# A change to a kernel

A Trainium2 kernel in raw Bass for eight cores. Each change is traced through the code before it is run; then its result is given, and at the end why.

## The inputs

From the reference program:

~~~python
kernel_name = 'mk_seq_preln_d2_jaxref_1024_3ebe4b'
~~~

The reference program's inputs, by name, type and shape, before any split over the cores:

~~~text
L0_attn_x: float32 [8, 2048, 1024]
L0_attn_norm_scale: float32 [1024]
L0_attn_w_in: float32 [1024, 4256]
L0_attn_conv_weight: float32 [4, 2048]
L0_attn_conv_bias: float32 [2048]
L0_attn_A_log: float32 [32]
L0_attn_dt_bias: float32 [32]
L0_attn_w_out: float32 [2048, 1024]
L0_ffn_W1: float32 [4096, 1024]
L0_ffn_b1: float32 [4096]
L0_ffn_W2: float32 [1024, 4096]
L0_ffn_b2: float32 [1024]
L1_attn_Wq: float32 [1024, 1024]
L1_attn_Wk: float32 [1024, 1024]
L1_attn_Wv: float32 [1024, 1024]
L1_attn_Wg: float32 [1024, 1024]
L1_attn_bg: float32 [1024]
L1_attn_Wo: float32 [1024, 1024]
L1_ffn_w_gate: int32 [3072, 1024]
L1_ffn_w_up: int32 [3072, 1024]
L1_ffn_w_down: int32 [1024, 3072]
~~~

## The kernel

This version passes the check below. Parts that the changes do not touch are left out, as marked.

~~~python
from contextlib import ExitStack
import numpy as np
import concourse.bass as bass
import concourse.mybir as mybir
from concourse.bass_utils import run_bass_kernel_spmd
from concourse.alu_op_type import AluOpType as ALU
F32 = mybir.dt.float32
BF16 = mybir.dt.bfloat16
I32 = mybir.dt.int32
AF = mybir.ActivationFunctionType
AX = mybir.AxisListType
D = 1024
T = 2048
DI = 2048
NH = 32
KC = 8
TILE = 512
PHASES = "ABCD"
class Scope:
    def __init__(self, nc, main, prefix):
        self.nc, self.main, self.prefix = nc, main, prefix
        self.stack = ExitStack()
    def sb(self, name, shape, dtype):
        return self.stack.enter_context(self.nc.sbuf_tensor(self.prefix + name, shape, dtype))
    def ps(self, name, shape, dtype):
        return self.stack.enter_context(self.nc.psum_tensor(self.prefix + name, shape, dtype))
    def sems(self, names):
        return {n: self.main.enter_context(self.nc.semaphore(self.prefix + n)) for n in names.split()}
    def close(self):
        self.stack.close()
def phase_A(nc, main, G):
    ntiles = T // TILE
    NQ = 4
    NG = 6
    NS = 8
    NU = 50
    P = Scope(nc, main, "pA_")
    xr, sid, sidb = G["xr"], G["sid"], G["sidb"]
    def ext(name, shape):
        return nc.dram_tensor(name, shape, F32, kind="ExternalInput").ap()
    W = ext("A_W", [NU, 128, 1024])
# ... lines 42 to 50 left out
    wt = nc.dram_tensor("A_wt_scr", [NU, 128, 1024 + 32], BF16).ap()[:, :, 0:1024]
    xn = G["xn0"]
    U = Scope(nc, main, "pAx_")
# ... lines 54 to 60 left out
    sbm = [P.sb(f"sbm{i}", [128, TILE + 4], BF16) for i in range(4)]
    halo = P.sb("halo", [128, 64], BF16)
# ... lines 63 to 77 left out
    BT = P.sb("BT", [128, 256], BF16)
# ... lines 79 to 92 left out
    CE = [P.sb(f"CE{i}", [128, TILE], BF16) for i in range(4)]
    eb = [P.sb(f"eb{i}", [128, TILE], F32) for i in range(2)]
    cvt = eb
    U = Scope(nc, main, "pAu_")
# ... lines 97 to 99 left out
    U = Scope(nc, main, "pAv_")
    xq = [U.sb(f"xq{i}", [128, TILE], BF16) for i in range(4)]
    t1 = [U.sb(f"t1_{i}", [128, TILE], F32) for i in range(2)]
    rms, var = t1
    U.close()
    eps = G["eps"]
    onesD = G["onesD"]
    U = Scope(nc, main, "pAp_")
    bank = [U.ps(f"bank{i}", [128, 512], F32) for i in range(8)]
    U.close()
    U = Scope(nc, main, "pAq_")
    bankb = [U.ps(f"bankb{i}", [128, 1024], BF16) for i in range(8)]
    U.close()
    stat = bank[6:8]
    expb = (bank[0], bank[5])
    gate_first = (3, 4, 5, 0, 2, 3)
    S = P.sems("d_ini d_late d_x0 d_x0b d_x1 d_x2 d_x3 d_c0 d_c1 d_c2 d_c3 d_c4 d_c5 d_c6 d_w0 d_w1 d_w2 d_w3 d_w4 d_w5 d_w6 d_w7 "
               "d_L v_sel v_ini a_eA v_eA a_xq p_st a_ln v_ln v_xn g_res "
               "p_pj a_pj a_cx v_cv a_cv a_dt v_dt p_ms v_ms a_bt p_gt a_gt p_hT v_X v_X2 p_sU v_st a_sb g_dec "
               "d_s0 d_s1 a_ws p_E a_E v_M p_y a_y g_CE v_yg p_w p_o v_o")
    G["ring"] = [S["d_w%d" % k] for k in range(NS)], 16 * NU * ntiles // NS
    def load_piece(e, k):
        if k >= 2:
            e.wait_ge(S["a_ws"], k - 1)
        e.dma_start(ws[k % 2][:], G["B_piece"](k)).then_inc(S["d_s%d" % (k % 2)], 16)
    FIRST, CONV, SCAN = (0, 6, 26, 45), (0, 4, 3, 3), (0, 10, 10, 10)
    AFTER_SCAN = {38: 0, 40: 1, 44: 2, 46: 3, 48: 4, 49: 5}
    def x_tile(i, c):
        return xr[:, c * T + i * TILE:c * T + (i + 1) * TILE]
    CASTS = (0, 2, 6, 10, 18, 24, 34)
    def nth_E(m):
        return 4 + m + max(0, min((m - 1) // 2, 12))
    def nth_eL(p):
        return p if p < 4 else 7 + 3 * (p - 4)
    def out_bank(i, dm):
        return bank[(10 + dm) % 6] if dm < 6 or i == ntiles - 1 else bank[dm]
    def unit_used(n):
        i, u = divmod(n, NU)
        if u < 18:
            return S["p_pj"], 18 * i + u + 1
        if u < 34:
            return S["p_gt"], 16 * i + u - 17
        return S["p_o" if u % 2 else "p_w"], 8 * i + (u - 34) // 2 + 1
    def bcast(ap, shape, axis):
        return ap.unsqueeze(axis).broadcast_to(shape)
    def sp(e):
        xv = xr[:].rearrange("p (c t) -> p c t", c=KC)
        xi = G["x_in"].rearrange("(c p) t -> p c t", p=128)
        e.dma_start(xv[:, 0:4, 0:TILE], xi[:, 0:4, 0:TILE]).then_inc(S["d_x0"], 16)
        e.dma_start(xv[:, 4:8, 0:TILE], xi[:, 4:8, 0:TILE]).then_inc(S["d_x0b"], 16)
        for i in range(ntiles):
            for u in range(NU):
# ... lines 152 to 154 left out
                if u == 18:
# ... lines 156 to 160 left out
                    for l in range(2):
                        for q in range(NQ):
                            e.dma_start(Rh[64 + 2 * q + l:65 + 2 * q + l, :].rearrange("l (h t) -> l h t", h=NH),
                                        Lst[32 * l:32 * l + 32, q * 128:(q + 1) * 128]).then_inc(S["d_L"], 16)
                if u == 24 and i + 1 < ntiles:
                    e.dma_start(xv[:, :, (i + 1) * TILE:(i + 2) * TILE],
# ... lines 167 to 179 left out
    def norm_sums(e, i, j):
        n = 16 * i + j
        if n >= 4:
            e.wait_ge(S["p_st"], n - 3)
        e.activation(xq[n % 4][:], x_tile(i % ntiles, j // 2), AF.Square if j % 2 else AF.Copy).then_inc(S["a_xq"], 1)
    def norm_scales(e, i):
        b = 6 * i
        e.wait_ge(S["p_st"], 16 * i + 15)
        if i > 0:
            e.wait_ge(S["g_res"], 24 * i)
            e.wait_ge(S["v_xn"], 16 * i)
        e.activation(mean[:], stat[0][:, 0:TILE], AF.Copy).then_inc(S["a_ln"], 1)
        e.wait_ge(S["a_ln"], b + 1)
        e.activation(rms[:], mean[:], AF.Square).then_inc(S["a_ln"], 1)
        e.wait_ge(S["v_ln"], 4 * i + 1)
        e.activation(rstd[:], var[:], AF.Ln, bias=eps[:, 0:1]).then_inc(S["a_ln"], 1)
        e.wait_ge(S["a_ln"], b + 3)
        e.activation(rstd[:], rstd[:], AF.Exp, scale=-0.5).then_inc(S["a_ln"], 1)
        e.wait_ge(S["v_ln"], 4 * i + 3)
        e.activation(var[:], var[:], AF.Ln, bias=epsr[:, 0:1]).then_inc(S["a_ln"], 1)
        e.wait_ge(S["a_ln"], b + 5)
        e.activation(var[:], var[:], AF.Exp, scale=-0.5).then_inc(S["a_ln"], 1)
    def plain_scales(e, a):
        n = ntiles + a
        b = 6 * ntiles + 3 * a
        e.wait_ge(S["p_st"], 16 * n + 15)
        e.wait_ge(S["v_xn"], 16 * n)
        e.wait_ge(S["g_res"], 24 * ntiles)
        e.activation(rms[:], stat[0][:, 0:TILE], AF.Square).then_inc(S["a_ln"], 1)
        e.wait_ge(S["v_ln"], 4 * ntiles + a + 1)
        e.activation(rstd[:], var[:], AF.Ln, bias=eps[:, 0:1]).then_inc(S["a_ln"], 1)
        e.wait_ge(S["a_ln"], b + 2)
        e.activation(rstd[:], rstd[:], AF.Exp, scale=-0.5).then_inc(S["a_ln"], 1)
    def sum_piece(e, k):
        e.wait_ge(S["d_s%d" % (k % 2)], 16 * (k // 2 + 1))
        e.activation(ws[k % 2][:], ws[k % 2][:], AF.Abs,
                     accum_out=G["acc"][:, k:k + 1]).then_inc(S["a_ws"], 1)
    def conv_silu(e, i, c):
        n = 16 * i + c
        e.wait_ge(S["v_cv"], 5 * n + 4)
        if i > 0 and c == 0:
            e.wait_ge(S["p_o"], 8 * i)
        e.activation(hb[:, c * TILE:(c + 1) * TILE], cvt[n % 2][:], AF.Silu).then_inc(S["a_cv"], 1)
    def gate_silu(e, i, j):
        n = 16 * i + j
        r = gate_first[j] if j < NG else (j - NG) % 6
        e.wait_ge(S["p_gt"], n + 1)
        if n >= NG:
            e.wait_ge(S["v_yg"], n - NG + 1)
        e.activation(sg[n % NG][:], bank[r][:, 0:TILE], AF.Silu).then_inc(S["a_gt"], 1)
    def exp_L(e, i, p):
        n = 16 * i + p
        e.wait_ge(S["p_E"], 48 * i + nth_eL(p) + 1)
        if n >= 2:
            e.wait_ge(S["g_CE"], n - 1)
        e.activation(eb[n % 2][:], expb[nth_eL(p) % 2][:, 0:TILE], AF.Exp, scale=-1.0).then_inc(S["a_E"], 1)
    def y_out(e, i, b):
        q, k = divmod(b, 4)
        e.wait_ge(S["p_y"], 32 * i + 2 * b + 2)
        dst = hb[:].rearrange("p (j t) -> p j t", j=16)[:, 4 * k:4 * k + 4, q * 128:(q + 1) * 128]
        e.activation(dst, bank[2 + b % 2][:, 0:TILE].rearrange("p (j t) -> p j t", j=4),
                     AF.Copy).then_inc(S["a_y"], 1)
    def state_cast(e, i, q):
        n = 4 * i + q
        e.wait_ge(S["v_st"], 2 * n + 2)
        if n >= 1:
            e.wait_ge(S["p_y"], 8 * n)
        dst = stateb[(n + 1) % 2][:].rearrange("p (j f c) -> p j f c", j=16, f=2)
        src = state[:].rearrange("p (j c) -> p j c", j=16)
        for half in range(2):
            r = slice(64 * half, 64 * half + 64)
            e.activation(dst[r, :, half, :], src[r], AF.Copy).then_inc(S["a_sb"], 1)
    def act(e):
        e.dma_start(scw[:], convT).then_inc(S["d_ini"], 16)
# ... lines 254 to 258 left out
        e.dma_start(shalf[:], halfs).then_inc(S["d_ini"], 16)
        e.wait_ge(S["v_ini"], 1)
        e.wait_ge(S["d_x0"], 16)
        for j in range(16):
# ... lines 263 to 266 left out
        e.wait_ge(S["d_ini"], 112)
        e.activation(negA[:], salog[:], AF.Exp).then_inc(S["a_eA"], 1)
        for i in range(ntiles):
            e.wait_ge(S["p_pj"], 18 * i + 1)
# ... lines 271 to 275 left out
            e.wait_ge(S["a_pj"], 18 * i + 1)
            e.activation(R1[:], R0[:], AF.Abs, bias=sdtb[:, 0:1]).then_inc(S["a_dt"], 1)
            e.wait_ge(S["a_dt"], 7 * i + 2)
            e.activation(R1[:], R1[:], AF.Exp, scale=-1.0).then_inc(S["a_dt"], 1)
            e.wait_ge(S["a_dt"], 7 * i + 3)
            e.activation(R1[:], R1[:], AF.Ln, bias=1.0).then_inc(S["a_dt"], 1)
            e.wait_ge(S["p_pj"], 18 * i + 2)
            if i > 0:
                e.wait_ge(S["g_CE"], 16 * i)
            e.activation(C2[:], bank[1][:, 0:TILE], AF.Copy).then_inc(S["a_pj"], 1)
            for c in range(16):
                n = 16 * i + c
                src = bank[(2 + c) % 6]
                e.wait_ge(S["p_pj"], 18 * i + 3 + c)
                if n >= 4:
                    e.wait_ge(S["v_cv"], 5 * (n - 3))
                e.activation(sbm[n % 4][:, 3:3 + TILE], src[:, 0:TILE], AF.Copy).then_inc(S["a_cx"], 1)
                if n >= 2:
                    e.wait_ge(S["a_cv"], n - 1)
                e.activation(cvt[n % 2][:], src[:, 0:TILE], AF.Identity, scale=scw[:, 4 * c + 3:4 * c + 4],
                             bias=scb[:, c:c + 1]).then_inc(S["a_pj"], 1)
                if c == 1:
                    e.wait_ge(S["v_dt"], 10 * i + 7)
                    if i > 0:
                        e.wait_ge(S["p_E"], 48 * i)
                        e.wait_ge(S["d_L"], 128 * i)
                    e.activation(Lst[0:32, :], R2[:], AF.Copy, scale=-1.0).then_inc(S["a_dt"], 1)
                    e.activation(R1[:], R2[:], AF.Exp).then_inc(S["a_dt"], 1)
                if c == 2:
                    e.wait_ge(S["v_dt"], 10 * i + 9)
                    e.activation(R3[:], R3[:], AF.Exp).then_inc(S["a_dt"], 1)
# ... lines 307 to 350 left out
    def norm_dve(e, i):
        b = 4 * i
        e.wait_ge(S["p_st"], 16 * i + 16)
        e.wait_ge(S["a_ln"], 6 * i + 2)
        e.tensor_tensor(var[:], stat[1][:, 0:TILE], rms[:], ALU.subtract).then_inc(S["v_ln"], 1)
        e.wait_ge(S["a_ln"], 6 * i + 4)
        e.tensor_tensor(rms[:], rstd[:], rstd[:], ALU.mult).then_inc(S["v_ln"], 1)
        e.wait_ge(S["v_ln"], b + 2)
        e.tensor_tensor(var[:], rms[:], var[:], ALU.mult).then_inc(S["v_ln"], 1)
        e.wait_ge(S["a_ln"], 6 * i + 6)
        e.tensor_tensor(stat[1][:, 0:TILE], rstd[:], var[:], ALU.mult).then_inc(S["v_ln"], 1)
        if i > 0:
            e.wait_ge(S["p_gt"], 16 * i)
    def norm_chunk(e, i, c):
        n = 16 * i + 2 * c
        e.tensor_tensor(t1[c % 2][:], x_tile(i, c), stat[0][:, 0:TILE], ALU.subtract).then_inc(S["v_xn"], 1)
        if c == 0:
            e.wait_ge(S["v_ln"], 4 * i + 4)
        e.wait_ge(S["v_xn"], n + 1)
        e.scalar_tensor_tensor(xn[:, c * TILE:(c + 1) * TILE], t1[c % 2][:], snsc[:, c:c + 1], stat[1][:, 0:TILE],
                               ALU.mult, ALU.mult).then_inc(S["v_xn"], 1)
    def plain_dve(e, a, dst):
        n = ntiles + a
        b = 6 * ntiles + 3 * a
        e.wait_ge(S["p_st"], 16 * n + 16)
        e.wait_ge(S["a_ln"], b + 1)
        e.tensor_tensor(var[:], stat[1][:, 0:TILE], rms[:], ALU.subtract).then_inc(S["v_ln"], 1)
        e.wait_ge(S["p_gt"], 16 * ntiles)
        e.wait_ge(S["a_ln"], b + 3)
        for c in range(KC):
            e.tensor_tensor(t1[c % 2][:], x_tile(a, c), stat[0][:, 0:TILE], ALU.subtract).then_inc(S["v_xn"], 1)
            e.wait_ge(S["v_xn"], 16 * n + 2 * c + 1)
            e.tensor_tensor(dst[:, c * TILE:(c + 1) * TILE], t1[c % 2][:], rstd[:], ALU.mult).then_inc(S["v_xn"], 1)
    def add_out(e, i, dm):
        if dm == 0:
            e.wait_ge(S["g_res"], 24 * (i + 1))
        e.wait_ge(S["p_o"], 8 * i + dm + 1)
        e.tensor_tensor(x_tile(i, dm), x_tile(i, dm), out_bank(i, dm)[:, 0:TILE], ALU.add).then_inc(S["v_o"], 1)
# ... lines 389 to 401 left out
                                 zero32[:, 0:1], ALU.mult, ALU.add).then_inc(S["v_dt"], 1)
    def dt_second(e, i):
        e.wait_ge(S["a_dt"], 7 * i + 5)
        e.wait_ge(S["v_dt"], 10 * i + 7)
        e.scalar_tensor_tensor(Lst[32:64, :], R2[:], -1.0, Lst[0:32, :], ALU.mult,
                               ALU.subtract).then_inc(S["v_dt"], 1)
        L4 = R2[:].rearrange("p (q t) -> p q t", q=NQ)
        e.tensor_tensor(R3[:].rearrange("p (q t) -> p q t", q=NQ), L4[:, :, 127:128].broadcast_to([NH, NQ, 128]),
                        L4, ALU.subtract).then_inc(S["v_dt"], 1)
        e.wait_ge(S["a_dt"], 7 * i + 6)
        e4 = R1[:].rearrange("p (q t) -> p q t", q=NQ)
        e.tensor_tensor(eLd[:].rearrange("p (q j) -> p q j", q=NQ), bcast(spick[:], [NH, NQ, 16], 1),
                        e4[:, :, 127:128].broadcast_to([NH, NQ, 16]), ALU.mult).then_inc(S["v_dt"], 1)
    def conv(e, i, c):
        n = 16 * i + c
        b = 5 * n
        src = sbm[n % 4]
        hal = halo[:, 4 * c:4 * c + 3]
        e.tensor_copy(src[:, 0:3], hal).then_inc(S["v_cv"], 1)
        e.wait_ge(S["a_cx"], n + 1)
        e.wait_ge(S["a_pj"], 18 * i + 3 + c)
        for k in range(3):
            e.wait_ge(S["v_cv"], b + 1 + k)
            e.scalar_tensor_tensor(cvt[n % 2][:], src[:, k:k + TILE], scw[:, 4 * c + k:4 * c + k + 1], cvt[n % 2][:],
                                   ALU.mult, ALU.add).then_inc(S["v_cv"], 1)
        e.tensor_copy(hal, src[:, TILE:TILE + 3]).then_inc(S["v_cv"], 1)
    def hT(q, hh):
        return bankb[3 if q == 0 and hh == 1 else 4][:].rearrange("p (j f c) -> p j f c", j=8, f=2)
    def x_out_of_psum(e, i, q, hh):
        n = 4 * i + q
        if hh == 0 and n >= 2:
            e.wait_ge(S["p_y"], 8 * (n - 1))
        e.wait_ge(S["p_hT"], 2 * n + hh + 1)
        xv = Xd[n % 2][:].rearrange("p (j k c) -> p j k c", j=16, k=3)
        dt = msb[:, q * 32 + 16 * hh:q * 32 + 16 * hh + 16].rearrange("p (j f) -> p j f", f=2)
        e.tensor_tensor(xv[:, 8 * hh:8 * hh + 8, 0:3:2, :], hT(q, hh),
                        bcast(dt, [128, 8, 2, 64], 3), ALU.mult).then_inc(S["v_X"], 1)
    def x_decayed(e, i, q, hh):
        n = 4 * i + q
        if hh == 0 and n >= 1:
            e.wait_ge(S["p_sU"], n)
        ed = msb[:, 128 + q * 32 + 16 * hh:128 + q * 32 + 16 * hh + 16].rearrange("p (j f) -> p j f", f=2)
        e.tensor_tensor(X2[:, 1024 * hh:1024 * hh + 1024].rearrange("p (j f c) -> p j f c", j=8, f=2), hT(q, hh),
                        bcast(ed, [128, 8, 2, 64], 3), ALU.mult).then_inc(S["v_X2"], 1)
    def dve(e):
# ... lines 447 to 453 left out
        e.memset(stateb[0][:], 0.0)
        e.memset(stateb[1][:], 0.0).then_inc(S["v_ini"], 1)
        for l in range(2):
            r = slice(32 * l, 32 * l + 32)
            e.tensor_copy(Rh[r, :].rearrange("k (h t) -> k h t", h=NH),
                          bcast(sid[r, r], [32, NH, 128], 2)).then_inc(S["v_sel"], 1)
        e.wait_ge(S["d_ini"], 112)
        e.wait_ge(S["v_ini"], 1)
        norm_dve(e, 0)
        for c in range(KC):
            norm_chunk(e, 0, c)
        e.wait_ge(S["a_eA"], 1)
        e.tensor_scalar(negA[:], negA[:], -1.0, None, ALU.mult, ALU.bypass).then_inc(S["v_eA"], 1)
        e.wait_ge(S["v_eA"], 1)
        for i in range(ntiles):
            dt_first(e, i)
# ... lines 470 to 507 left out
                hj = hb[:, j * TILE:(j + 1) * TILE]
                e.tensor_tensor(hj, hj, sg[(16 * i + j) % NG][:], ALU.mult).then_inc(S["v_yg"], 1)
            if i + 1 < ntiles:
                norm_dve(e, i + 1)
                for c in range(KC):
                    norm_chunk(e, i + 1, c)
                    if c >= 5:
                        add_out(e, i, c - 5)
            else:
                plain_dve(e, 0, xn)
                for dm in range(4):
                    add_out(e, i, dm)
                plain_dve(e, 1, xn1)
            for dm in range(3 if i + 1 < ntiles else 4, KC):
                add_out(e, i, dm)
    def pool(e):
        e.dma_start(wt[0:2], W[0:2]).then_inc(S["d_c0"], 16)
        e.wait_ge(S["d_x0b"], 16)
        e.dma_start(wt[2:6], W[2:6]).then_inc(S["d_c1"], 16)
        e.dma_start(wt[6:10], W[6:10]).then_inc(S["d_c2"], 16)
        e.dma_start(Lst[64:72, :], lrow).then_inc(S["d_late"], 16)
        e.dma_start(slate[:], late).then_inc(S["d_late"], 16)
        e.dma_start(wt[10:18], W[10:18]).then_inc(S["d_c3"], 16)
        for i in range(ntiles):
            for c in range(KC):
                b = 24 * i + 3 * c
                tmp = ptmp[c % 2]
                if c == 0:
                    e.wait_ge(S["a_ln"], 6 * i + 4)
                e.tensor_tensor(tmp[:], x_tile(i, c), mean[:], ALU.subtract).then_inc(S["g_res"], 1)
                e.wait_ge(S["g_res"], b + 1)
                e.tensor_tensor(tmp[:], tmp[:], rstd[:], ALU.mult).then_inc(S["g_res"], 1)
                e.wait_ge(S["g_res"], b + 2)
                e.wait_ge(S["v_xn"], 16 * i + 2 * c + 1)
                e.tensor_tensor(x_tile(i, c), x_tile(i, c), tmp[:], ALU.add).then_inc(S["g_res"], 1)
            if i == 0:
                e.dma_start(wt[18:24], W[18:24]).then_inc(S["d_c4"], 16)
            e.wait_ge(S["a_pj"], 18 * i + 2)
            for pc in range(16):
                m = 16 * i + pc
                q = pc // 4
                n = 4 * i + q
                if pc % 4 == 2:
                    e.wait_ge(S["v_ms"], 2 * i + 1)
                    if n >= 1:
                        e.wait_ge(S["v_st"], 2 * n)
                        e.wait_ge(S["a_sb"], 2 * n)
                    sv = state[:].rearrange("p (j c) -> p j c", j=16)
                    e.tensor_tensor(sv, sv, bcast(msb[:, 256 + 16 * q:272 + 16 * q], [128, 16, 64], 2),
                                    ALU.mult).then_inc(S["g_dec"], 1)
                e.wait_ge(S["a_E"], 48 * i + nth_eL(pc) + 1)
                if m >= 4:
                    e.wait_ge(S["p_y"], 2 * m - 6)
                e.tensor_tensor(CE[m % 4][:].rearrange("p (j t) -> p j t", j=4),
                                eb[m % 2][:].rearrange("p (j t) -> p j t", j=4),
                                bcast(C2[:, q * 128:(q + 1) * 128], [128, 4, 128], 1),
                                ALU.mult).then_inc(S["g_CE"], 1)
                if i == 0 and pc == 0:
                    e.dma_start(wt[24:34], W[24:34]).then_inc(S["d_c5"], 16)
                if i == 0 and pc == 4:
                    e.dma_start(wt[34:50], W[34:50]).then_inc(S["d_c6"], 16)
    def norm_pe(e, i, j):
        e.wait_ge(S["a_xq"], 16 * i + j + 1)
        e.matmul(stat[j % 2][:, 0:TILE], onesD[:], xq[(16 * i + j) % 4][:], start=(j < 2),
                 stop=(j >= 14)).then_inc(S["p_st"], 1)
    def project(e, i, u, dst):
        n = NU * i + u
        e.wait_ge(S["d_w%d" % (n % NS)], 16 * (n // NS + 1))
        for k in range(KC):
            op = e.matmul(dst[:, 0:TILE], ring[n % NS][:, k * 128:(k + 1) * 128], xn[:, k * TILE:(k + 1) * TILE],
                          start=(k == 0), stop=(k == KC - 1))
        return op
    def exp_free(e, i, s):
        if s >= 2:
            e.wait_ge(S["a_E"], 48 * i + s - 1)
    def exponents(e, i, m):
        q, g = divmod(m, 8)
        s = nth_E(m)
        exp_free(e, i, s)
        e.matmul(expb[s % 2][:, 0:TILE], Lst[:, q * 128:(q + 1) * 128], Rh[:, g * 512:(g + 1) * 512],
                 start=True, stop=False)
        e.matmul(expb[s % 2][:, 0:TILE], sidb[:], slate[:], start=False, stop=True).then_inc(S["p_E"], 1)
    def rows_L(e, i, p):
        q, b = divmod(p, 4)
        s = nth_eL(p)
        exp_free(e, i, s)
        for k in range(4):
            j = 4 * b + k
            op = e.matmul(expb[s % 2][:, k * 128:(k + 1) * 128], Rh[0:64, j * 256 + 64:j * 256 + 192],
                          Lst[0:64, q * 128:(q + 1) * 128], start=True, stop=True)
        op.then_inc(S["p_E"], 1)
    def transposes(e, i, q, hh):
        n = 2 * (4 * i + q) + hh
        if q > 0:
            e.wait_ge(S["v_X"], n)
            e.wait_ge(S["v_X2"], n)
        for c in range(8):
            op = e.transpose(bankb[3 if q == 0 and hh == 1 else 4][:, c * 128:(c + 1) * 128],
                             hb[:, (8 * hh + c) * TILE + q * 128:(8 * hh + c) * TILE + (q + 1) * 128], sidb[:])
        op.then_inc(S["p_hT"], 1)
    def pe(e):
        id32 = sid[0:32, 0:32]
        e.wait_ge(S["v_ini"], 1)
        for j in range(16):
            norm_pe(e, 0, j)
        for i in range(ntiles):
            e.wait_ge(S["v_xn"], 16 * (i + 1))
            for u in range(18):
                if u >= 6:
# ... lines 617 to 649 left out
            if i == 0:
                e.wait_ge(S["v_sel"], 2)
                e.wait_ge(S["d_late"], 32)
            for p in range(4):
                rows_L(e, i, p)
            e.wait_ge(S["d_L"], 128 * (i + 1))
            for m in range(32):
                q, g = divmod(m, 8)
# ... lines 658 to 680 left out
                for k in range(2):
# ... lines 682 to 684 left out
                    M = Mb[m % 4]
# ... lines 686 to 717 left out
            for dm in range(KC):
                if i + 1 == ntiles and dm == 4:
                    e.wait_ge(S["v_xn"], 16 * (ntiles + 1))
                    for j in range(16):
                        norm_pe(e, ntiles + 1, j)
                if dm < 6:
                    e.wait_ge(S["a_gt"], 16 * i + 11 + dm)
                elif i + 1 < ntiles:
                    e.wait_ge(S["v_xn"], 16 * (i + 2))
                else:
                    e.wait_ge(S["v_o"], 8 * i + dm - 5)
# ... lines 729 to 740 left out
def norm_tensors(P, G):
    return dict(onesD=G["onesD"], eps=G["eps"], xq=P.sb("xq", [128, 16 * TILE], BF16),
                m2=P.sb("m2", [128, TILE], F32), var=P.sb("var", [128, TILE], F32),
                rstd=P.sb("rstd", [128, TILE], F32), t1=[P.sb(f"t1_{i}", [128, TILE], F32) for i in range(2)])
def norm_cast(e, S, i, j, xr, L, tile=None):
    tile = i if tile is None else tile
    if j == 0 and i > 0:
        e.wait_ge(S["p_st"], 2 * i)
    c = j // 2
    e.activation(L["xq"][:, j * TILE:(j + 1) * TILE], xr[:, c * T + tile * TILE:c * T + (tile + 1) * TILE],
                 AF.Square if j % 2 else AF.Copy).then_inc(S["a_xq"], 1)
def norm_pe(e, S, i, L):
    for half in range(2):
        if half == 0 and i > 0:
            e.wait_ge(S["v_xn"], 16 * i)
        for c in range(KC):
            e.wait_ge(S["a_xq"], 16 * i + 2 * c + half + 1)
            op = e.matmul(L["stat"][half][:, 0:TILE], L["onesD"][:],
                          L["xq"][:, (2 * c + half) * TILE:(2 * c + half + 1) * TILE],
                          start=(c == 0), stop=(c == KC - 1))
        op.then_inc(S["p_st"], 1)
def norm_act(e, S, i, L):
    e.wait_ge(S["p_st"], 2 * i + 1)
    if i > 0:
        e.wait_ge(S["v_var"], i)
    e.activation(L["m2"][:], L["stat"][0][:, 0:TILE], AF.Square).then_inc(S["a_m2"], 1)
    e.wait_ge(S["v_var"], i + 1)
    if i > 0:
        e.wait_ge(S["v_xn"], 16 * i)
    e.activation(L["rstd"][:], L["var"][:], AF.Ln, bias=L["eps"][:, 0:1]).then_inc(S["a_rs"], 1)
    e.wait_ge(S["a_rs"], 2 * i + 1)
    e.activation(L["rstd"][:], L["rstd"][:], AF.Exp, scale=-0.5).then_inc(S["a_rs"], 1)
def norm_dve(e, S, i, xr, L, xn, free, tile=None):
    tile = i if tile is None else tile
    e.wait_ge(S["p_st"], 2 * i + 2)
    e.wait_ge(S["a_m2"], i + 1)
    if i > 0:
        e.wait_ge(S["a_rs"], 2 * i - 1)
    e.tensor_tensor(L["var"][:], L["stat"][1][:, 0:TILE], L["m2"][:], ALU.subtract).then_inc(S["v_var"], 1)
    for c in range(KC):
        xc = xr[:, c * T + tile * TILE:c * T + (tile + 1) * TILE]
        n = 16 * i + 2 * c
        e.tensor_tensor(L["t1"][c % 2][:], xc, L["stat"][0][:, 0:TILE], ALU.subtract).then_inc(S["v_xn"], 1)
        if c == 0:
            e.wait_ge(S["a_rs"], 2 * i + 2)
            if free is not None:
                e.wait_ge(*free)
        e.wait_ge(S["v_xn"], n + 1)
        e.tensor_tensor(xn[:, c * TILE:(c + 1) * TILE], L["t1"][c % 2][:], L["rstd"][:],
                        ALU.mult).then_inc(S["v_xn"], 1)
def phase_B(nc, main, G, before):
    ntiles = T // TILE
    FF = 4096
    NFC = FF // 128
    NS = 8
    NW = 6
    LEAD = 6
    P = Scope(nc, main, "pB_")
    xr = G["xr"]
    b1T = nc.dram_tensor("B_b1T", [128, NFC], F32, kind="ExternalInput").ap()
    b2T = nc.dram_tensor("B_b2T", [128, KC], F32, kind="ExternalInput").ap()
    wt = nc.dram_tensor("B_wt_scr", [32, 128, 2048], BF16).ap()
    P.sb("xn1", [128, KC * TILE], BF16)
    xn = [G["xn0"], G["xn1"]]
    L = norm_tensors(P, G)
# ... lines 806 to 816 left out
    S = P.sems("d_ini d_s0 d_s1 d_s2 d_s3 d_s4 d_s5 d_t0 d_t1 d_t2 d_t3 d_t4 d_t5 d_t6 d_t7 "
               "v_ini v_sc p_sc a_sg v_tn a_xq p_st a_m2 v_var a_rs v_xn p_h a_h p_o v_o")
    d_w, w0 = G["ring"]
    def place(r):
        return ("up", "down")[r // 8 % 2], r // 16, r % 8
    def piece(m):
        kind, h, k = place(m // 2)
        unit = 8 * h + k if kind == "up" else 16 + 2 * k + h
        return G["B_piece"](2 * unit + m % 2)
    def bound(m):
        w = 0 if place(m // 2)[0] == "up" else 1
        return thr[:, w:w + 1]
    def unit_used(n):
        p, r = divmod(n, 32)
        kind, h, k = place(r)
        if kind == "up":
            return S["p_h"], 64 * p + 32 * h + 4 * k + 4
        return S["p_o"], 32 * p + 16 * h + 2 * k + 2
    def load_unit(e, n):
        e.wait_ge(*unit_used(n - NS))
        e.wait_ge(S["d_t%d" % (n % NS)], 64)
        e.dma_start(ring[n % NS][:], wt[n % 32]).then_inc(d_w[n % NS], 16)
    def store_unit(e, n):
        e.wait_ge(S["v_tn"], 2 * n + 2)
        e.dma_start(wt[n], ring[n % NS][:]).then_inc(S["d_t%d" % (n % NS)], 16)
    def bank_free(e, g):
        if g >= 6:
            b, r = divmod(g - 6, 48)
            if r < 32:
                e.wait_ge(S["a_h"], 32 * b + r + 1)
            else:
                e.wait_ge(S["v_o"], 16 * b + r - 32 + 1)
# ... lines 849 to 863 left out
    def signs(e, n):
        for m in (2 * n, 2 * n + 1):
            e.wait_ge(S["d_s%d" % (m % NW)], 16 * (m // NW + 1))
            if m >= 3:
                e.wait_ge(S["v_tn"], m - 2)
            e.activation(wsg[m % 3][:], ws[m % NW][:], AF.Sign, bias=bound(m)).then_inc(S["a_sg"], 1)
    def norm_tile(e, n):
        for j in range(16):
            norm_cast(e, S, n, j, xr, L, (n + 2) % 4)
        norm_act(e, S, n, L)
# ... lines 874 to 896 left out
    def pool(e):
        for sem, v in before:
            e.wait_ge(sem, v)
        for w in range(5):
            e.wait_ge(S["p_h"], (66, 74, 82, 98, 106)[w])
            G["cast_C"](e, w)
    def ternary(e, n):
        if n >= NS:
            e.wait_ge(*unit_used(n - NS))
            e.wait_ge(S["d_t%d" % (n % NS)], 16 * (n // NS))
        for m in (2 * n, 2 * n + 1):
            e.wait_ge(S["a_sg"], m + 1)
            e.scalar_tensor_tensor(ring[n % NS][:, (m % 2) * 1024:(m % 2 + 1) * 1024], ws[m % NW][:], bound(m),
                                   wsg[m % 3][:], ALU.is_gt, ALU.min).then_inc(S["v_tn"], 1)
    def add_down(e, p, r):
# ... lines 912 to 914 left out
        for a in range(2):
# ... lines 916 to 920 left out
            if h == 0:
                e.scalar_tensor_tensor(xc, src, sb2[:, k:k + 1], xc, ALU.add, ALU.add).then_inc(S["v_o"], 1)
            else:
                e.tensor_tensor(xc, xc, src, ALU.add).then_inc(S["v_o"], 1)
    def dve(e):
        for sem, v in before:
            e.wait_ge(sem, v)
        e.memset(onesf[:], 1.0).then_inc(S["v_ini"], 1)
        e.reduce_sum(tot[:], G["acc"][:].rearrange("p (w m) -> p w m", w=2), axis=AX.X).then_inc(S["v_sc"], 1)
        e.wait_ge(S["p_sc"], 1)
# ... lines 931 to 950 left out
    def unit_there(e, n):
        if n < 32:
            e.wait_ge(S["v_tn"], 2 * n + 2)
        else:
            e.wait_ge(d_w[n % NS], w0 + 16 * (n // NS - 3))
    def pe(e):
        for sem, v in before:
            e.wait_ge(sem, v)
        e.wait_ge(S["v_ini"], 1)
        e.wait_ge(S["v_sc"], 1)
        e.matmul(pkm[0][:, 0:2], onesf[:], tot[:], start=True, stop=True).then_inc(S["p_sc"], 1)
        e.wait_ge(S["v_sc"], 2)
        for p in range(2):
            for r in range(32):
# ... lines 965 to 968 left out
                if kind == "up":
                    for g in range(4 * k, 4 * k + 4):
                        b, a = g // 2 % 2, g % 2
                        if p == 1 and r == 0 and b == 0:
                            e.wait_ge(S["v_xn"], 16 * (a + 1))
                        bank_free(e, base + g)
                        for c in range(KC):
# ... lines 976 to 997 left out
def phase_C(nc, main, G, before):
    ntiles = T // TILE
    P = Scope(nc, main, "pC_")
    xr, onesD, eps = G["xr"], G["onesD"], G["eps"]
    W = G["cws"]
    cast = G["S_cast"]
    bgT = nc.dram_tensor("C_bgT", [128, KC], F32, kind="ExternalInput").ap()
# ... lines 1005 to 1010 left out
    KS = P.sb("KS", [128, D], BF16)
# ... lines 1012 to 1018 left out
    U = Scope(nc, main, "pCu_")
    Wk = U.sb("Wk", [128, KC * D], BF16)
    U.close()
    Z = Scope(nc, main, "pCv_")
    zs = Z.sb("zs", [128, KC * TILE], F32)
    U = Scope(nc, main, "pCw_")
# ... lines 1025 to 1027 left out
    U = Scope(nc, main, "pCx_")
# ... lines 1029 to 1034 left out
    S = P.sems("d_bg d_k0 d_k1 d_v0 d_v1 d_q d_g d_o v_ini a_xq p_st a_ln v_ln v_xn "
               "p_kv v_k1 a_k v_k a_v p_acc a_kv p_q v_q1 a_q v_q p_den v_den a_z p_g a_g v_zg p_num v_o2 p_w v_w")
    def x_tile(i, c):
        return xr[:, c * T + i * TILE:c * T + (i + 1) * TILE]
    def xs(i, k):
        if i == 0:
            return xn0[:, k * TILE:(k + 1) * TILE]
        return xn[:, (i * KC + k) * TILE:(i * KC + k + 1) * TILE]
    def half_of(w, h):
        return w[:, 4096 * h:4096 * h + 4096]
    def block(w, k, fc):
        o = (fc // 4) * 4096 + k * 512 + (fc % 4) * 128
        return w[:, o:o + 128]
# ... lines 1048 to 1067 left out
    def norm_sums(e, i, j):
        n = 16 * (i - 1) + j
        if n >= 8:
            e.wait_ge(S["p_st"], n - 7)
        e.activation(xq[n % 8][:], x_tile(i, j // 2), AF.Square if j % 2 else AF.Copy).then_inc(S["a_xq"], 1)
    def norm_scales(e, i):
        e.wait_ge(S["p_st"], 16 * i)
        if i > 1:
            e.wait_ge(S["v_xn"], 16 * (i - 1))
        e.activation(mean[:], stat[0][:, 0:TILE], AF.Copy).then_inc(S["a_ln"], 1)
        e.wait_ge(S["a_ln"], 4 * i - 3)
        e.activation(rstd[:], mean[:], AF.Square).then_inc(S["a_ln"], 1)
        e.wait_ge(S["v_ln"], i)
        e.activation(rstd[:], var[:], AF.Ln, bias=eps[:, 0:1]).then_inc(S["a_ln"], 1)
        e.wait_ge(S["a_ln"], 4 * i - 1)
        e.activation(rstd[:], rstd[:], AF.Exp, scale=-0.5).then_inc(S["a_ln"], 1)
    def act(e):
        for sem, v in before:
            e.wait_ge(sem, v)
        e.wait_ge(S["v_ini"], 1)
        for i in range(ntiles):
            for tc in range(4):
# ... lines 1090 to 1109 left out
        e.wait_ge(S["p_acc"], 4 * ntiles)
        e.wait_ge(S["v_ini"], 2)
        for b in range(3):
            w = 3 if b < 2 else 2
            src = kvb[b][:, 0:130 * w].rearrange("p (j c) -> p j c", c=130)
            for half in range(2):
                r = slice(64 * half, 64 * half + 64)
                dst = KVb[r, 384 * b:384 * b + 128 * w].rearrange("p (j f c) -> p j f c", f=2, c=64)[:, :, half, :]
                e.activation(dst, src[r, :, 65 * half:65 * half + 64], AF.Copy).then_inc(S["a_kv"], 1)
                dst = KS[r, 384 * b:384 * b + 128 * w].rearrange("p (j f c) -> p j f c", f=2, c=64)[:, :, half, :]
                e.activation(dst, src[r, :, 65 * half + 64:65 * half + 65].broadcast_to([64, w, 64]),
# ... lines 1121 to 1141 left out
    def order(kind, j):
        if kind == "q":
            return j
        if kind == "den":
            return 8 + j
        if kind == "g":
            return 16 + max(2 * j - 1, 0)
        if kind == "num":
            return 16 + min(2 * j + 2, 15)
        return 32 + j
    def g_bank(m):
        return bank[order("g", m % 8) % 8]
# ... lines 1154 to 1168 left out
    def norm_var(e, i):
        e.wait_ge(S["p_st"], 16 * i)
        e.wait_ge(S["a_ln"], 4 * i - 2)
        e.tensor_tensor(var[:], stat[1][:, 0:TILE], rstd[:], ALU.subtract).then_inc(S["v_ln"], 1)
    def norm_chunk(e, i, c):
        n = 16 * (i - 1) + 2 * c
        e.tensor_tensor(t1[c % 2][:], x_tile(i, c), mean[:], ALU.subtract).then_inc(S["v_xn"], 1)
        if c == 0:
            e.wait_ge(S["a_ln"], 4 * i)
        e.wait_ge(S["v_xn"], n + 1)
        e.tensor_tensor(xs(i, c), t1[c % 2][:], rstd[:], ALU.mult).then_inc(S["v_xn"], 1)
    def k_elu(e, i, tc, half):
        n = 16 * i + 4 * tc + half
        m = 8 * i + 2 * tc + half
        e.wait_ge(S["p_kv"], n + 1)
        if m >= 3:
            e.wait_ge(S["v_k"], m - 2)
        e.tensor_scalar(et[m % 3][:], rb[n % 3][:, 0:512], 0.0, None, ALU.min, ALU.bypass).then_inc(S["v_k1"], 1)
    def k_out(e, i, tc, half):
        n = 16 * i + 4 * tc + half
        m = 8 * i + 2 * tc + half
        e.wait_ge(S["a_k"], m + 1)
        if i > 0:
            e.wait_ge(S["p_acc"], 4 * (i - 1) + tc + 1)
        e.scalar_tensor_tensor(kt[:, tc * D + half * 512:tc * D + half * 512 + 512], rb[n % 3][:, 0:512], 0.0,
                               et[m % 3][:], ALU.max, ALU.add).then_inc(S["v_k"], 1)
    def dve(e):
        for sem, v in before:
            e.wait_ge(sem, v)
        e.memset(vA[:], 1.0).then_inc(S["v_ini"], 1)
        e.memset(KVb[:], 0.0)
        e.memset(KS[:], 0.0).then_inc(S["v_ini"], 1)
        for i in range(ntiles):
            for tc in range(4):
# ... lines 1203 to 1213 left out
        for i in range(ntiles):
            for fc in range(KC):
# ... lines 1216 to 1218 left out
                if m >= 3:
                    e.wait_ge(S["v_q"], m - 2)
                e.tensor_scalar(et[m % 3][:], src[:, 0:TILE], 0.0, None, ALU.min, ALU.bypass).then_inc(S["v_q1"], 1)
                if fc > 0:
                    q_out(e, i, fc - 1)
# ... lines 1224 to 1243 left out
    def q_out(e, i, fc):
        m = 8 * i + fc
        e.wait_ge(S["a_q"], m + 1)
        if i > 0 and fc == 0:
            e.wait_ge(S["p_w"], 8 * i)
        e.scalar_tensor_tensor(qb[:, fc * TILE:(fc + 1) * TILE], bank[order("q", fc) % 8][:, 0:TILE], 0.0,
                               et[m % 3][:], ALU.max, ALU.add).then_inc(S["v_q"], 1)
    def pool(e):
        for sem, v in before:
            e.wait_ge(sem, v)
        for i in range(4):
            e.wait_ge(S["p_kv"], 12 + 16 * i)
            G["cast_D"](e, i)
    def norm_pe(e, i, j):
        if j == 0 and i > 1:
            e.wait_ge(S["v_ln"], i - 1)
            e.wait_ge(S["a_ln"], 4 * (i - 2) + 1)
        e.wait_ge(S["a_xq"], 16 * (i - 1) + j + 1)
        e.matmul(stat[j % 2][:, 0:TILE], onesD[:], xq[(16 * i + j) % 8][:], start=(j < 2),
                 stop=(j >= 14)).then_inc(S["p_st"], 1)
    def kv_sums(e, i, tc):
        e.wait_ge(S["v_k"], 8 * i + 2 * tc + 2)
        e.wait_ge(S["a_v"], 8 * i + 2 * tc + 2)
        for j in range(8):
            op = e.matmul(kvb[j // 3][:, (j % 3) * 130:(j % 3) * 130 + 130], kt[:, tc * D + j * 128:tc * D + j * 128 + 128],
                          vA[:, tc * 1040 + j * 130:tc * 1040 + j * 130 + 130],
                          start=(i == 0 and tc == 0 and j % 3 == 0), stop=(i == ntiles - 1 and tc == 3),
                          skip_group_check=True)
        op.then_inc(S["p_acc"], 1)
# ... lines 1273 to 1349 left out
def phase_D(nc, main, G, before):
    ntiles = T // TILE
    HID = 3072
    NFC = HID // 128
    NU, ND = 5, 3
    P = Scope(nc, main, "pD_")
# ... lines 1356 to 1359 left out
    L = norm_tensors(P, G)
# ... lines 1361 to 1367 left out
    S = P.sems("d_fin a_xq p_st a_m2 v_var a_rs v_xn "
# ... lines 1369 to 1372 left out
    def bank(n):
        return pkm[n % 6]
    def bank_free(e, n):
        if n >= 6:
            i, r = divmod(n - 6, 56)
            if r >= 48:
                e.wait_ge(S["v_o"], 8 * i + r - 48 + 1)
            elif r % 2 == 0:
                e.wait_ge(S["a_g"], 24 * i + r // 2 + 1)
            else:
                e.wait_ge(S["v_h"], 24 * i + r // 2 + 1)
# ... lines 1384 to 1427 left out
    def pool(e):
        for sem, v in before:
            e.wait_ge(sem, v)
# ... lines 1431 to 1483 left out
def build_fused(phases=PHASES):
    nc = bass.Bass("TRN2", target_bir_lowering=False)
    main = ExitStack()
    P = Scope(nc, main, "")
    x_in = nc.dram_tensor("x_in", [D, T], F32, kind="ExternalInput").ap()
    identf = nc.dram_tensor("identf", [128, 128], F32, kind="ExternalInput").ap()
    x_out = nc.dram_tensor("x_out", [D, T], F32, kind="ExternalOutput").ap()
# ... lines 1491 to 1495 left out
    S = P.sems("d_id v_init d_fin")
    wgu = nc.dram_tensor("D_wgu", [24, 128, 2048], I32, kind="ExternalInput").ap()
    wd = nc.dram_tensor("D_wd", [8, 128, 3072], I32, kind="ExternalInput").ap()
    wgus = nc.dram_tensor("D_wgu_scr", [24, 128, 2048], BF16).ap()
    wds = nc.dram_tensor("D_wd_scr", [8, 128, 3072], BF16).ap()
    cw = nc.dram_tensor("C_W", [5, 2, 128, 4096], F32, kind="ExternalInput").ap()
    cws = nc.dram_tensor("C_W_scr", [5, 2, 128, 4096 + 64], BF16).ap()[:, :, :, 0:4096]
    wB = nc.dram_tensor("B_W", [32, 128, 2048], F32, kind="ExternalInput").ap()
    acc = P.sb("acc", [128, 64], F32)
    S_cast = P.sems("d_cgu d_cd d_cc")
    Z = Scope(nc, main, "")
    xn0 = Z.sb("xn0", [128, KC * TILE], BF16)
    G = dict(xr=xr, xn0=xn0, sid=sid, sidb=sidb, onesD=onesD, eps=eps,
             x_in=x_in, d_id=S["d_id"], x_out=x_out, wgus=wgus, wds=wds, cws=cws, acc=acc, S_cast=S_cast)
    def piece_B(m):
        return wB[m // 2][:, (m % 2) * 1024:(m % 2 + 1) * 1024]
    G["B_piece"] = piece_B
    def cast_C(e, w):
        if w > 0:
            e.wait_ge(S_cast["d_cc"], 16 * w)
        e.dma_start(cws[w], cw[w]).then_inc(S_cast["d_cc"], 16)
    def cast_D(e, i):
        if i > 0:
            e.wait_ge(S_cast["d_cgu"], 16 * i)
        e.dma_start(wgus[6 * i:6 * i + 6], wgu[6 * i:6 * i + 6]).then_inc(S_cast["d_cgu"], 16)
        e.dma_start(wds[2 * i:2 * i + 2], wd[2 * i:2 * i + 2]).then_inc(S_cast["d_cd"], 16)
# ... lines 1522 to 1534 left out
    def _(e):
        e.dma_start(sid[:], identf).then_inc(S["d_id"], 16)
        for part in parts:
            part["sp"](e)
        if "D" not in phases:
            for sem, v in done:
                e.wait_ge(sem, v)
            e.dma_start(x_out.rearrange("(c p) t -> p c t", p=128),
                        xr[:].rearrange("p (c t) -> p c t", c=KC)).then_inc(S["d_fin"], 16)
            e.wait_ge(S["d_fin"], 16)
    @block.scalar
    def _(e):
        e.wait_ge(S["v_init"], 1)
        for part in parts:
            part["act"](e)
    @block.vector
    def _(e):
        e.wait_ge(S["d_id"], 16)
        e.tensor_copy(sidb[:], sid[:])
        e.memset(onesD[:], 1.0 / D)
        e.memset(eps[:], 1e-5).then_inc(S["v_init"], 1)
        e.wait_ge(S["v_init"], 1)
        for part in parts:
            part["dve"](e)
    @block.gpsimd
    def _(e):
        for part in parts:
            part["pool"](e)
    @block.tensor
    def _(e):
        e.wait_ge(S["v_init"], 1)
        for part in parts:
            part["pe"](e)
    main.close()
    return nc
def _units_A(w_in, w_out):
    pad = np.zeros((D, 32), np.float32)
    B, C = w_in[:, 4128:4192], w_in[:, 4192:4256]
    w = np.concatenate([B, w_in[:, 4096:4128], pad, C, C, w_in[:, 2048:4096], w_in[:, 0:2048]], axis=1)
    u1 = w.reshape(KC, 128, 34, 128).transpose(2, 1, 0, 3).reshape(34, 128, 1024)
    u2 = w_out.reshape(2, 8, 128, KC, 128).transpose(3, 0, 2, 1, 4).reshape(16, 128, 1024)
    return np.ascontiguousarray(np.concatenate([u1, u2]))
def _units_B(W1, W2):
    u1 = W1.reshape(16, 2, 128, KC, 128).transpose(0, 4, 1, 3, 2).reshape(16, 128, 2048)
    u2 = W2.reshape(KC, 128, 2, 16, 128).transpose(0, 2, 4, 3, 1).reshape(16, 128, 2048)
    return np.ascontiguousarray(np.concatenate([u1, u2]))
def _units_C(ws):
    return np.ascontiguousarray(np.stack([w.reshape(KC, 128, 2, 512).transpose(2, 1, 0, 3).reshape(2, 128, 4096)
                                          for w in ws]))
def _units_gu(wg, wu):
    w = np.stack([wg, wu]).reshape(2, 24, 128, KC, 128)
    return np.ascontiguousarray(w.transpose(1, 4, 0, 3, 2).reshape(24, 128, 2048))
def _units_d(wd):
    return np.ascontiguousarray(wd.reshape(KC, 128, 24, 128).transpose(0, 3, 2, 1).reshape(KC, 128, 3072))
def _prep_inputs(inputs):
# ... lines 1590 to 1596 left out
    com = dict(
        A_W=_units_A(np.asarray(inputs["L0_attn_w_in"], f32), np.asarray(inputs["L0_attn_w_out"], f32)),
# ... lines 1599 to 1604 left out
        A_late=np.tile(np.where(s > t, f32(-1e30), f32(0)), (1, 4)).astype(f32),
# ... lines 1606 to 1608 left out
        B_W=_units_B(np.asarray(inputs["L0_ffn_W1"], f32), np.asarray(inputs["L0_ffn_W2"], f32)),
        B_b1T=np.ascontiguousarray(np.asarray(inputs["L0_ffn_b1"], f32).reshape(32, 128).T),
        B_b2T=np.ascontiguousarray(np.asarray(inputs["L0_ffn_b2"], f32).reshape(8, 128).T),
        C_W=_units_C([np.asarray(inputs["L1_attn_" + n], f32) for n in ("Wk", "Wv", "Wq", "Wg", "Wo")]),
# ... lines 1613 to 1624 left out
def kernel(**inputs):
    maps = _prep_inputs(inputs)
    nc = build_fused()
    res = run_bass_kernel_spmd(nc, maps, core_ids=list(range(len(maps))))
    out = np.stack([np.ascontiguousarray(r["x_out"].T) for r in res.results])
    return out.astype(np.float32)
~~~

## The check

Each version is built for the chip and then run in the instruction-level simulator with its race detector on. The run must end, and the outputs must be finite and agree with the reference within bounds. A version can fail by a data race, a semaphore race, a deadlock, NaN or inf, wrong values, a read of memory that it has not written, or a refusal by the build. The simulator fills memory that was never written with NaN and refuses most reads of bytes that still belong to an earlier tile. The race detector takes semaphore waits and drains, with what follows from them, as order. Queue order serves between TensorE's matmuls and transposes, except in the row-tile case below; on another engine it does not order a compute instruction's write after an earlier compute instruction's read, whatever the distance. It also counts as data races, when nothing orders them, two engines on one PSUM bank and 32-partition quadrant, reads included; two matmuls from different row tiles of one tiling mode into one bank and quadrant; and two Pool instructions in which different Q7 cores both read or both write the same 16 partitions, the cores being counted from each operand's start partition. A wait on an engine's compute instruction covers its earlier compute instructions. Most reads of SBUF or PSUM bytes last written under another tensor's name are refused, padding included.

## Change 1, to the kernel above

~~~diff
--- before.py
+++ after.py
@@ -114,7 +114,7 @@
     expb = (bank[0], bank[5])
     gate_first = (3, 4, 5, 0, 2, 3)
     S = P.sems("d_ini d_late d_x0 d_x0b d_x1 d_x2 d_x3 d_c0 d_c1 d_c2 d_c3 d_c4 d_c5 d_c6 d_w0 d_w1 d_w2 d_w3 d_w4 d_w5 d_w6 d_w7 "
-               "d_L v_sel v_ini a_eA v_eA a_xq p_st a_ln v_ln v_xn g_res "
+               "d_L v_sel v_ini a_eA v_eA a_xq p_st a_ln v_ln v_xn g_res g_h "
                "p_pj a_pj a_cx v_cv a_cv a_dt v_dt p_ms v_ms a_bt p_gt a_gt p_hT v_X v_X2 p_sU v_st a_sb g_dec "
                "d_s0 d_s1 a_ws p_E a_E v_M p_y a_y g_CE v_yg p_w p_o v_o")
     G["ring"] = [S["d_w%d" % k] for k in range(NS)], 16 * NU * ntiles // NS
@@ -131,6 +131,8 @@
         return 4 + m + max(0, min((m - 1) // 2, 12))
     def nth_eL(p):
         return p if p < 4 else 7 + 3 * (p - 4)
+    def halo_in(i, c):
+        return 32 * i + (c + 1 if c < 4 else 2 * c - 2)
     def out_bank(i, dm):
         return bank[(10 + dm) % 6] if dm < 6 or i == ntiles - 1 else bank[dm]
     def unit_used(n):
@@ -216,7 +218,7 @@
                      accum_out=G["acc"][:, k:k + 1]).then_inc(S["a_ws"], 1)
     def conv_silu(e, i, c):
         n = 16 * i + c
-        e.wait_ge(S["v_cv"], 5 * n + 4)
+        e.wait_ge(S["v_cv"], 3 * n + 3)
         if i > 0 and c == 0:
             e.wait_ge(S["p_o"], 8 * i)
         e.activation(hb[:, c * TILE:(c + 1) * TILE], cvt[n % 2][:], AF.Silu).then_inc(S["a_cv"], 1)
@@ -288,7 +290,7 @@
                 src = bank[(2 + c) % 6]
                 e.wait_ge(S["p_pj"], 18 * i + 3 + c)
                 if n >= 4:
-                    e.wait_ge(S["v_cv"], 5 * (n - 3))
+                    e.wait_ge(S["g_h"], halo_in(i, c))
                 e.activation(sbm[n % 4][:, 3:3 + TILE], src[:, 0:TILE], AF.Copy).then_inc(S["a_cx"], 1)
                 if n >= 2:
                     e.wait_ge(S["a_cv"], n - 1)
@@ -414,17 +416,16 @@
                         e4[:, :, 127:128].broadcast_to([NH, NQ, 16]), ALU.mult).then_inc(S["v_dt"], 1)
     def conv(e, i, c):
         n = 16 * i + c
-        b = 5 * n
+        b = 3 * n
         src = sbm[n % 4]
-        hal = halo[:, 4 * c:4 * c + 3]
-        e.tensor_copy(src[:, 0:3], hal).then_inc(S["v_cv"], 1)
+        e.wait_ge(S["g_h"], halo_in(i, c))
         e.wait_ge(S["a_cx"], n + 1)
         e.wait_ge(S["a_pj"], 18 * i + 3 + c)
         for k in range(3):
-            e.wait_ge(S["v_cv"], b + 1 + k)
+            if k > 0:
+                e.wait_ge(S["v_cv"], b + k)
             e.scalar_tensor_tensor(cvt[n % 2][:], src[:, k:k + TILE], scw[:, 4 * c + k:4 * c + k + 1], cvt[n % 2][:],
                                    ALU.mult, ALU.add).then_inc(S["v_cv"], 1)
-        e.tensor_copy(hal, src[:, TILE:TILE + 3]).then_inc(S["v_cv"], 1)
     def hT(q, hh):
         return bankb[3 if q == 0 and hh == 1 else 4][:].rearrange("p (j f c) -> p j f c", j=8, f=2)
     def x_out_of_psum(e, i, q, hh):
@@ -520,6 +521,19 @@
                 plain_dve(e, 1, xn1)
             for dm in range(3 if i + 1 < ntiles else 4, KC):
                 add_out(e, i, dm)
+    def put_halo(e, i, c):
+        n = 16 * i + c
+        if n >= 4:
+            e.wait_ge(S["v_cv"], 3 * (n - 3))
+        if c < 4 and i > 0:
+            e.wait_ge(S["g_h"], 32 * i)
+        if n == 0:
+            e.wait_ge(S["v_ini"], 1)
+        e.tensor_copy(sbm[n % 4][:, 0:3], halo[:, 4 * c:4 * c + 3]).then_inc(S["g_h"], 1)
+    def keep_halo(e, i, c):
+        n = 16 * i + c
+        e.wait_ge(S["a_cx"], n + 1)
+        e.tensor_copy(halo[:, 4 * c:4 * c + 3], sbm[n % 4][:, TILE:TILE + 3]).then_inc(S["g_h"], 1)
     def pool(e):
         e.dma_start(wt[0:2], W[0:2]).then_inc(S["d_c0"], 16)
         e.wait_ge(S["d_x0b"], 16)
@@ -542,6 +556,12 @@
                 e.tensor_tensor(x_tile(i, c), x_tile(i, c), tmp[:], ALU.add).then_inc(S["g_res"], 1)
             if i == 0:
                 e.dma_start(wt[18:24], W[18:24]).then_inc(S["d_c4"], 16)
+            for c in range(4):
+                put_halo(e, i, c)
+            for c in range(16):
+                keep_halo(e, i, c)
+                if c + 4 < 16:
+                    put_halo(e, i, c + 4)
             e.wait_ge(S["a_pj"], 18 * i + 2)
             for pc in range(16):
                 m = 16 * i + pc
~~~

### Trace

1. The diff, hunk by hunk.
   - Semaphore list: adds `g_h` to phase A.
   - `halo_in(i, c)`: the count of `g_h` at which the halo of chunk c in tile i is in place.
   - `conv_silu`: the wait on `v_cv` goes from `5 * n + 4` to `3 * n + 3`.
   - `act`: before writing `sbm[n % 4][:, 3:515]`, for n >= 4, the `v_cv` wait becomes a `g_h` wait.
   - `conv`: both `tensor_copy` instructions leave VectorE; b becomes 3n; the first tap no longer waits on `v_cv`.
   - `put_halo` and `keep_halo`: new Pool copies between `halo[:, 4c:4c+3]` and `sbm[n % 4]`.
   - `pool`: per tile, four puts, then 16 keeps interleaved with the remaining 12 puts, all ahead of the CE loop.

2. Does `halo_in` match the issue order? In one tile put 0..3 make counts 1..4. Then come keep 0 (5), put 4 (6), keep 1 (7), put 5 (8), up to keep 11 (27), put 15 (28), and keep 12..15 (29..32). So put c for c >= 4 is count 2c - 2: c=4 gives 6, c=9 gives 16, c=15 gives 28. A tile adds 32, and the base is `32 * i`. The formula agrees at every point tried.

3. Does `v_cv` counting hold? Each conv now makes three increments. Chunk n starts at b = 3n, tap 1 waits for b+1, tap 2 for b+2, and the last tap makes 3n+3. `conv_silu` waits for 3n+3, the last tap. For n=0 that is 3; for n=63 it is 192, the total. The printed waits are consistent.

4. Are the inputs of tap 0 covered without a `v_cv` wait? Tap 0 reads `src[:, 0:512]` and `cvt[n % 2]`. Columns 0..2 come from put n, covered by `e.wait_ge(S["g_h"], halo_in(i, c))`. Columns from 3 come from ScalarE, covered by `a_cx` at n+1. `cvt` comes from the Identity activation, covered by `a_pj` at 18i+3+c: two increments for R0 and C2, then one per chunk. In the conv stage the previous user of `cvt`, chunk n-2, is behind the `a_cv` wait on ScalarE. Nothing is open here.

5. Can ScalarE overwrite `sbm` too early? At n=4 it waits for `g_h` 6, which is put 4. Put 4 waited for `v_cv` 3, so conv 0 has finished reading slot 0. Keep 0 (count 5) is earlier on Pool, and a wait on an engine's compute instruction covers its earlier compute instructions. At i=1, c=0 the wait is for 33: put 0 of tile 1 waited for `g_h` 32, thus all keeps of tile 0, and for `v_cv` 3·13 = 39, conv 12, the last reader of slot 0. Both kinds of reader are ahead of the write.

6. Puts across tiles: put c of tile i reads `halo` bytes written by keep c of tile i-1. `if c < 4 and i > 0: e.wait_ge(S["g_h"], 32 * i)` runs before put 0, so every later Pool instruction sees all those keeps complete. In tile 0 the put at n == 0 waits for `v_ini` 1. The memset of `halo` would lie in the unprinted lines of `dve`, and its place is not visible, so nothing is built on it.

7. Which access follows a put on the same bytes of `halo`? Keep c of the same tile writes `halo[:, 4c:4c+3]`, which put c read. Both are Pool compute instructions, and by the check queue order on Pool does not order a compute instruction's write after an earlier compute instruction's read, whatever the distance. The Trainium skill's GPSIMD engine page adds that completion of one Pool instruction does not hold back the next. A wait is needed. The only wait in `keep_halo` is `e.wait_ge(S["a_cx"], n + 1)`. Does `a_cx` carry the completion of put c?

   For n >= 4 it does: ScalarE waited for `g_h` at `halo_in(i, c)` before the activation that increments `a_cx` to n+1. Middle trip i=1, c=7: ScalarE waits for 32+12 = 44, which is put 7, then raises `a_cx` to 24, for which keep 7 waits. Last trip n=63: ScalarE waits for 96+28 = 124, then raises `a_cx` to 64.

8. For n = 0..3 the guard `if n >= 4` skips the `g_h` wait. Trip n=0: Pool issues put 0 (reads `halo[:, 0:3]`), then put 1, 2 and 3, which meet no wait because n < 4 and i = 0. Next is keep 0, which waits for `a_cx` 1 and writes `halo[:, 0:3]`. `a_cx` 1 is raised by ScalarE after `p_pj` 3, with no dependence on `g_h` in the printed lines.

   Could an unprinted line link them? `g_h` is new, so unchanged lines cannot wait on it. Its printed waiters are `conv`, ScalarE at n >= 4 and Pool at i > 0. Conv 0 itself waits for `a_cx` 1 before its first `v_cv` increment, so nothing that follows conv 0 can precede `a_cx` 1. Pool's own later semaphores, `g_dec` and `g_CE`, rise only after the halo loop. No path from put 0 to `a_cx` 1 remains: the read by put 0 and the write by keep 0 are unordered.

9. Is there order for keeps 1..3? Put 4 waits for `v_cv` 3, conv 0, which waited for `g_h` 1. So keep 1 is behind put 0 only, while its bytes `halo[:, 4:7]` were read by put 1 (count 2). Put 5 waits for `v_cv` 6 and brings count 2, but it is issued after keep 1. Keeps 2 and 3 lag by one in the same way: conv 1 gives count 2, and put 2 is count 3. ScalarE's `a_cv` wait at c=2 gives keep 3 only conv 0. Chunks 0..3 of tile 0 all have the gap. In the old code the `v_cv` waits between the taps stood between the two copies on VectorE; that chain went with the removed lines.

10. Remaining places. Pool operands are SBUF bf16 and legal, and both copies start at partition 0, so each Q7 core keeps its own partitions. Deadlock: put n needs conv n-4; conv n needs put n and ScalarE chunk n; ScalarE chunk n >= 4 needs put n. The chain goes backwards in n only. Pool's CE work comes after the loop, and no printed step of the conv stage needs this tile's CE. `g_h` has a single incrementing engine. The middle of `act`, `dve` and `pe` is partly left out, and no claim rests on it.

11. Weighing: counts, the `sbm` slots and the cross-tile halo are sound. The fault is the write after read on `halo` between put c and keep c for c = 0..3 in tile 0. It does not depend on timing for a detector that takes waits as order. In practice the read would land first, so the values would likely be right. The expected outcome is a data race reported on `halo` early in phase A.

Verdict before the run: it fails with a data race (chance of passing: 6 in 100).

### Result

The version failed with a data race.

~~~text
RaceCondition: Single-core race (core 0)
WRITE(pA_halo) without proper synchronization with prior op READ(pA_halo) which is Pool instruction #36, but this WRITE is only synchronized with Pool instructions through #33.
Prior Instruction I-7818 :  PL TensorCopy out=[dt.bfloat16@pA_sbm0_set:[[516, 128], [1, 3]]] in=[dt.bfloat16@pA_halo_set:[[64, 128], [1, 3]]]  update:S[pA_g_h]++1
Current Instruction I-7823 :  PL TensorCopy out=[dt.bfloat16@pA_halo_set:[[64, 128], [1, 3]]] in=[dt.bfloat16@pA_sbm0_set+512:[[516, 128], [1, 3]]]  update:S[pA_g_h]++1
~~~

## Trying a fix

Step 8 found this fault. I-7818, Pool instruction #36, is put 0 reading `pA_halo`; I-7823 is keep 0 writing it, synchronized only through #33. Step 9's chunks 1 to 3 share it. `keep_halo` must itself wait for the `g_h` count of its own put.

~~~diff
--- before.py
+++ after.py
@@ -532,4 +532,5 @@
         e.tensor_copy(sbm[n % 4][:, 0:3], halo[:, 4 * c:4 * c + 3]).then_inc(S["g_h"], 1)
     def keep_halo(e, i, c):
+        e.wait_ge(S["g_h"], halo_in(i, c))
         n = 16 * i + c
         e.wait_ge(S["a_cx"], n + 1)
~~~

In tile 0 keeps 0 to 3 now wait for counts 1 to 4, raised by puts 0 to 3; later keeps wait for counts of puts already issued, so no deadlock arises. No increment is added, and all increments of `g_h` come from Pool in order. The remaining risk is a left-out line that still uses the old `v_cv` totals or orders something through the removed copies. Chance of passing: 86 in 100.

The patched version passed the check.

The pass confirms that the added wait orders each keep after its own put; the patched version was not run on a chip. It cures the fault and keeps both copies on Pool. From n = 4 on, ScalarE's `g_h` wait already carried this order, so there the new wait is redundant. The forecast's worry about left-out lines was a guess, and the check found no fault there.

## Why change 1 failed

The deciding rule is the check's: off TensorE, queue order does not order a compute instruction's write after an earlier compute instruction's read. In the earlier kernel both copies were on VectorE, and the taps' `v_cv` waits stood between them.

A chip would likely be unharmed (not run). Both halo operands cover all partitions from the same start, and the Trainium skill's GPSIMD engine page has each core finish its share of one instruction before starting the next, so the same core reads and later writes each byte.

The trace in hindsight. The prediction before the run was right, and step 8 decided it. Step 9's extension to keeps 1 to 3 agrees with the code; the message shows only keep 0, and the patched version waits at every keep. Step 6 left the memset of `halo` unseen; the pass of the patched version settles that for the simulator.

To carry over. When a read and a later rewrite of the same bytes sit on one engine other than TensorE, as here on Pool, look for a path of semaphore waits or a drain from the read to the write, and test it at the first trips, where a guard such as `if n >= 4` skips the wait that carries it.
